# A change to a kernel

A Trainium2 kernel in raw Bass. Each change is traced through the code before it is run; then its result is given, and at the end why.

## The inputs

From the reference program:

~~~python
kernel_name = 'mk_cond_resid_d4_seqx_r4_aca9e0'
~~~

The reference program's inputs, by name, type and shape:

~~~text
x: float32 [64, 64, 512]
itok_B_1_198: int32 [64]
itok_B_0_7: int32 [64]
fside_8xS_0: float32 [8, 64]
L0_cond_weights: float32 [200, 64, 64]
L1_cond_weights: float32 [8, 64, 64]
L2_cond_weights: float32 [8, 64, 64]
L3_cond_Wg: float32 [512, 2048]
L3_cond_Wu: float32 [512, 2048]
L3_cond_Wd: float32 [2048, 512]
L3_cond_Ag: float32 [8, 512, 16]
L3_cond_Bg: float32 [8, 16, 2048]
L3_cond_Au: float32 [8, 512, 16]
L3_cond_Bu: float32 [8, 16, 2048]
L3_cond_Ad: float32 [8, 2048, 16]
L3_cond_Bd: float32 [8, 16, 512]
~~~

## The kernel

This version passes the check below. Parts that the changes do not touch are left out, as marked.

~~~python
from contextlib import ExitStack
import concourse.bass as bass
from concourse import mybir
F32 = mybir.dt.float32
F32R = mybir.dt.float32r
I32 = mybir.dt.int32
U32 = mybir.dt.uint32
ALU = mybir.AluOpType
ACT = mybir.ActivationFunctionType
P = 128
SAMPLES, C, T = 64, 64, 512
ADAPTERS, RANK = 8, 16
HIDDEN = 2048
KC = T // P
BLOCKS = HIDDEN // P
PAIRS = SAMPLES // 2
HALVES = 2
HPAIRS = PAIRS // HALVES
TP = 4
TILES = HPAIRS // TP
TOK = TP * P
STEPS = BLOCKS * TILES
BODY = 2 * TILES
TURNS = STEPS // BODY
CHUNKS = ((0, 512), (512, 1024), (1024, 1536), (1536, 1664))
WCOLS = CHUNKS[-1][1]
GATE, UP, DOWN, ADOWN = (lo for lo, _ in CHUNKS)
NCH = len(CHUNKS)
ACH = 2
ADAPTERS_IN = -1
FIRST_BLOCK = ((), (), (0, 1), (2, 3))
CONV = ACH + NCH * BLOCKS
DB = TP + 1
BCH = 4
BCOLS = BLOCKS * 2 * P // BCH
def cond_resid_kernel(nc, x, subject, adapter, w0_rows, w1_rows, w2_rows, bias_t, w_all, a_all, b_rows, bd_rows, out):
    b_table = nc.dram_tensor("b_table", (2 * P * BLOCKS, 2 * P), F32).ap()
    e_table = nc.dram_tensor("e_table", (ADAPTERS * C, C), F32).ap()
    x3_next = nc.dram_tensor("x3_next", (HPAIRS, P, T), F32).ap()
    with ExitStack() as ctx:
        def sb(name, shape, dt=F32):
            return ctx.enter_context(nc.sbuf_tensor(name, shape, dt))
        def bank(name):
            return ctx.enter_context(nc.psum_tensor(name, [P, 512], F32))
        def sem(name):
            return ctx.enter_context(nc.semaphore(name))
        xt_hi = sb("xt_hi", [P, KC, TILES * TOK], F32R)
        xt_lo = sb("xt_lo", [P, KC, TILES * TOK], F32R)
        acc = sb("acc", [P, HPAIRS, T])
        u = sb("u", [P, 2, TILES * TOK], F32R)
        vacc = sb("vacc", [P, TILES * TOK])
# ... lines 52 to 55 left out
        silu = sb("silu", [P, TOK])
        h = sb("h", [P, TOK])
        h_hi = sb("h_hi", [P, 2, TOK], F32R)
        h_lo = sb("h_lo", [P, 2, TOK], F32R)
        xn = sb("xn", [P, 2, T])
# ... lines 61 to 66 left out
        eb_hi = sb("eb_hi", [P, TP, C], F32R)
        eb_lo = sb("eb_lo", [P, TP, C], F32R)
# ... lines 69 to 74 stand in the diff
        bdn_hi = sb("bdn_hi", [P, T], F32R)
        bdn_lo = sb("bdn_lo", [P, T], F32R)
# ... lines 77 to 84 left out
        bias = sb("bias", [P, PAIRS])
# ... lines 86 to 92 left out
        idx_w = sb("idx_w", [P, PAIRS, 2], I32)
        idx_b0 = sb("idx_b0", [P, PAIRS], I32)
        idx_b = sb("idx_b", [P, 2, PAIRS], I32)
        idx_now = sb("idx_now", [P, 2], I32)
        pg = [bank(f"pg{i}") for i in range(2)]
        pu = [bank(f"pu{i}") for i in range(2)]
# ... lines 99 to 105 stand in the diff
        eb_four = [eb_raw[:, :, :], four(acc[:, 15, 0:TP * C]), four(acc[:, 15, TP * C:2 * TP * C]),
                   four(h[:, 0:TP * C]), eb_raw[:, :, :]]
        em_four = four(xn[:, 1, :])
        b_raws = [vacc[:, 0:BCOLS], vacc[:, BCOLS:2 * BCOLS],
                  acc[:, 8:10, :].rearrange("p j n -> p (j n)"), acc[:, 10:12, :].rearrange("p j n -> p (j n)")]
        b_parts = [[u[:, part, j * BCOLS:(j + 1) * BCOLS] for part in range(2)] for j in range(2)] \
            + [[xt[:, j, TOK:TOK + BCOLS] for xt in (xt_hi, xt_lo)] for j in range(2)]
        ints_in = sem("ints_in")
        e0_in = sem("e0_in")
        x_in = [sem(f"x_in{t}") for t in range(TILES)]
# ... lines 116 to 122 stand in the diff
        xn_in = [sem(f"xn_in{i}") for i in range(2)]
        y_out = [sem(f"y_out{t}") for t in range(TILES)]
        e_in = sem("e_in")
        e_tile_in = [sem(f"e_tile_in{t}") for t in range(TILES)]
        b_got_in = [sem(f"b_got_in{i}") for i in range(2)]
        consts = sem("consts")
        pool_step = sem("pool_step")
# ... lines 130 to 137 left out
        e_hi_done = sem("e_hi_done")
        e_lo_done = sem("e_lo_done")
        e_sum_done = sem("e_sum_done")
        e_mm = sem("e_mm")
        e_add = sem("e_add")
        e_masked = sem("e_masked")
        bd_hi_done = sem("bd_hi_done")
        bd_done = sem("bd_done")
        lx_hi = sem("lx_hi")
        lx_lo_p = sem("lx_lo_p")
        lx_lo_v = sem("lx_lo_v")
        layer_mm = sem("layer_mm")
        layer_add = sem("layer_add")
# ... lines 151 to 153 left out
        a_mm = sem("a_mm")
        ua_hi = sem("ua_hi")
        ua_done = sem("ua_done")
        sel_done = sem("sel_done")
        sel_mm = sem("sel_mm")
        u_done = sem("u_done")
        v_zero = sem("v_zero")
# ... lines 161 to 163 left out
        up_mm = sem("up_mm")
        silu_done = sem("silu_done")
        h_done = sem("h_done")
        h_hi_done = sem("h_hi_done")
        h_lo_done = sem("h_lo_done")
        down_mm = sem("down_mm")
        down_add = sem("down_add")
# ... lines 171 to 192 left out
        def downs(n): return n + 1
        def adds(n): return n + 1
        def comb(q):
            return q + (TILES + 1 - HPAIRS)
# ... lines 197 to 201 left out
        def lows(q):
            if isinstance(q, int) and q < HPAIRS:
                return q // 2 + 1
            return q + (HPAIRS // 2 - HPAIRS + 1)
        ua_parts = [(xn_hi[:, :], xn_lo[:, :]), (ya_hi[:, :], ya_lo[:, :])]
# ... lines 207 to 218 stand in the diff
                lo, hi = CHUNKS[c]
                if not isinstance(blk, int):
                    src = w_all[bass.ds(blk, 1), :, lo:hi].rearrange("a p n -> (a p) n")
                elif blk == ADAPTERS_IN:
                    src = a_all[:, lo:hi]
                else:
                    src = w_all[blk, :, lo:hi]
                sp.dma_start(w_raw[:, lo:hi], src).then_inc(raw_in[c], 16)
            def load_x(t):
                src = x[2 * TP * t:2 * TP * (t + 1)].rearrange("(q s) c t -> (s c) q t", s=2)
                sp.dma_start(acc[:, TP * t:TP * (t + 1), :], src).then_inc(x_in[t], 16)
            def load_b(j):
                sp.dma_start(b_raws[j], b_rows[:, j * BCOLS:(j + 1) * BCOLS]).then_inc(b_in[j], 16)
            def store_b(j):
                sp.wait_ge(b_lo_done, j + 1)
# ... lines 234 to 240 stand in the diff
            sp.dma_start(ea_four[0], w1_rows.rearrange("(j p) n -> p j n", p=P)).then_inc(e0_in, 16)
            sp.dma_start(eb_four[0], w2_rows.rearrange("(j p) n -> p j n", p=P)).then_inc(e0_in, 16)
            sp.dma_start(ints[:, 0, :], subject.partition_broadcast(P)).then_inc(ints_in, 16)
            sp.dma_start(ints[:, 1, :], adapter.partition_broadcast(P)).then_inc(ints_in, 16)
# ... lines 245 to 268 stand in the diff
            sp.wait_ge(e_sum_done, TILES)
            load_x(3)
            sp.wait_ge(bd_done, TILES)
            load_xn(HPAIRS, 0)
            load_xn(HPAIRS + 1, 1)
            def store_y(half, t):
                first = 2 * TP * (half * TILES + t)
                sp.wait_ge(y_add, half * HPAIRS + TP * (t + 1))
# ... lines 277 to 282 left out
            def after_conversion(half, i, k, last):
                blk = i * 2 + k // TILES
# ... lines 285 to 299 left out
            def body(half, i, last):
                for k in range(BODY):
# ... lines 302 to 313 left out
                    if half == 0 and k % TILES == TILES - 1:
# ... lines 315 to 319 left out
                        else:
                            dst = x3_next[bass.ds(blk, 1)].rearrange("a p t -> (a p) t")
# ... lines 322 to 325 left out
            for half in range(HALVES):
# ... lines 327 to 336 left out
                if half == 0:
                    sp.wait_ge(x3_out[1], TURNS * 16)
# ... lines 339 to 346 stand in the diff
            chain = [0]
            def link(ins):
                chain[0] += 1
                ins.then_inc(pool_step, 1)
                gp.wait_ge(pool_step, chain[0])
            gp.iota(p_int[:, 0:1], [[0, 1]], base=0, channel_multiplier=1).then_inc(consts, 1)
            gp.iota(r_int[:, :], [[1, RANK]], base=P, channel_multiplier=-1).then_inc(consts, 1)
# ... lines 354 to 356 left out
            def wait_before_gather(semaphore, value):
                gp.wait_ge(semaphore, value)
                gp.sem_inc(may_gather, 1)
            def gather_rows(dst, table, rows, semaphore):
                gp.indirect_dma_start(out=dst, out_offset=None, in_=table,
                                      in_offset=bass.IndirectOffsetOnAxis(ap=rows.bitcast(U32), axis=0)
                                      ).then_inc(semaphore, 16)
# ... lines 364 to 373 left out
            def gather_b(half, m, parity, slot):
                for j in range(TP):
                    q = half * HPAIRS + (m % TILES) * TP + j
                    gp.indirect_dma_start(
                        out=b_got[:, slot, j, :].bitcast(F32), out_offset=None, in_=b_table,
                        in_offset=bass.IndirectOffsetOnAxis(ap=idx_b[:, parity, q:q + 1].bitcast(U32), axis=0)
                    ).then_inc(b_got_in[slot], 16)
# ... lines 381 to 390 stand in the diff
                gp.tensor_tensor(bd_lo[:, 0:1, :], em_one[:, :, :], bd_hi[:, 0:1, :], ALU.subtract
                                 ).then_inc(bd_done, 1)
            def split_x(q, j, source, first_half):
                hi, lo = layer_in(j, first_half)
                gp.wait_ge(lx_hi, q + 1)
                gp.tensor_tensor(lo, source, hi, ALU.subtract).then_inc(lx_lo_p, 1)
            def next_block(parity, count):
                gp.tensor_scalar(idx_b[:, parity, :], idx_b[:, 1 - parity, :], 1.0, None, ALU.add
                                 ).then_inc(idx_next, 1)
                wait_before_gather(idx_next, count)
            def split_odd(t):
                for j in (1, 3):
                    split_x(t * TP + j, j, acc[:, t * TP + j, :], True)
            def step_lo(slot, n):
                gp.wait_ge(h_hi_done, n + 1)
# ... lines 406 to 437 stand in the diff
                        m = k + 3
                        if m % TILES == 0:
                            next_block((m // TILES) % 2, i * 2 + (BLOCKS * half + m // TILES + 1))
# ... lines 441 to 461 stand in the diff
                gather_tile(t + 1)
# ... lines 463 to 469 stand in the diff
        @block.scalar
        def _(act):
            def copy(dst, src):
                return act.activation(dst, src, ACT.Copy)
            def comb_in(e, n):
                act.wait_ge(e_t_done, e + 1)
# ... lines 476 to 482 stand in the diff
                    act.wait_ge(layer_mm, layers)
                em = em_four if n == TP else em_one
                copy(bd_hi[:, 0:n, :], em[:, 0:n, :]).then_inc(bd_hi_done, 1)
            def split_x(q, j, source, first_half):
                hi, _ = layer_in(j, first_half)
                copy(hi, source).then_inc(lx_hi, 1)
            def w_high(half, blk, c, slot):
                lo, hi = CHUNKS[c]
                act.wait_ge(raw_in[c], raw_loads(half, blk, c) * 16)
                copy(w_hi[:, slot, lo:hi], w_raw[:, lo:hi]).then_inc(w_hi_done, 1)
# ... lines 493 to 500 stand in the diff
            def products(half, t):
                g = half * TILES + t
                for m, psum in enumerate(tile_banks(t)[1]):
                    act.wait_ge(a_mm, g * 2 + m + 1)
                    if g:
                        act.wait_ge(sel_mm, g * TP)
                    if half:
                        act.wait_ge(layer_mm, PAIRS)
                    copy(ua_parts[m][0], psum[:, :]).then_inc(ua_hi, 1)
            def opening(events):
# ... lines 511 to 531 left out
            def step_silu(n, slot):
                act.wait_ge(gate_mm, n + 1)
                act.wait_ge(h_done, hs(n))
                act.activation(silu[:, :], pg[slot][:, :], ACT.Silu).then_inc(silu_done, 1)
            def step_hi(n, slot, first=False):
                act.wait_ge(h_done, hs(n + 1))
                if not first:
                    act.wait_ge(down_mm, downs((n - 1) * DB))
                copy(h_hi[:, slot, :], h[:, :]).then_inc(h_hi_done, 1)
            def v_high(half, t):
                cols = slice(t * TOK, (t + 1) * TOK)
# ... lines 543 to 571 stand in the diff
                            w_high(half + 1, 0, c, 0)
# ... lines 573 to 589 stand in the diff
            act.wait_ge(bdn_done, 1)
            act.sem_inc(silu_done, 1)
            for half in range(HALVES):
                if half:
                    for c in range(ACH):
                        act.wait_ge(up_mm, half * STEPS)
                        w_high(half, ADAPTERS_IN, c, 1)
# ... lines 597 to 609 stand in the diff
            v_high(HALVES - 1, TILES - 1)
        @block.vector
        def _(dve):
            chain = [0]
            def link(ins):
                chain[0] += 1
                ins.then_inc(dve_step, 1)
                dve.wait_ge(dve_step, chain[0])
# ... lines 618 to 622 left out
            def comb_in(e):
# ... lines 624 to 644 left out
            def comb_in_one(e):
                dve.wait_ge(e_in, (e - TILES) * 2 * 16)
                dve.wait_ge(bd_done, e - 1)
                masked(em_one, ea_one[:, :, C:2 * C], 1).then_inc(e_t_done, 1)
# ... lines 649 to 660 left out
            def w_low(half, blk, c, slot):
                lo, hi = CHUNKS[c]
                dve.wait_ge(w_hi_done, conv(half, blk, c))
                dve.tensor_tensor(w_lo[:, slot, lo:hi], w_raw[:, lo:hi], w_hi[:, slot, lo:hi],
                                  ALU.subtract).then_inc(w_done, 1)
            def add_layer(q, dst, psum, bias_col):
                dve.wait_ge(layer_mm, q + 1)
                dve.scalar_tensor_tensor(out=dst, in0=psum[:, :], scalar=bias_col, in1=dst,
                                         op0=ALU.add, op1=ALU.add).then_inc(layer_add, 1)
# ... lines 670 to 683 left out
            def selectors(half, t, pairs):
                g = half * TILES + t
                for j in pairs:
                    first = 2 * (half * HPAIRS + t * TP + j)
                    if g * TP + j >= 2:
                        dve.wait_ge(sel_mm, g * TP + j - 1)
                    dve.tensor_tensor(
                        sel[:, j % 2],
                        pattern[:, :, :].unsqueeze(2).to_broadcast([P, 2, 2, 4 * RANK]),
                        onehot[:, first:first + 2].unsqueeze(1).unsqueeze(3).to_broadcast([P, 2, 2, 4 * RANK]),
                        ALU.mult).then_inc(sel_done, 1)
            def select(half, t):
# ... lines 696 to 703 stand in the diff
                for m, psum in enumerate(tile_banks(t)[2]):
                    dve.tensor_tensor(
                        u[:, m, t * TOK:(t + 1) * TOK].rearrange("p (j s c) -> p j s c", j=TP, s=2),
                        psum[:, :].rearrange("p (j s c) -> p j s c", j=TP, s=2),
                        half_mask[:, :].unsqueeze(1).unsqueeze(3).to_broadcast([P, TP, 2, C]),
                        ALU.mult).then_inc(u_done, 1)
            def opening(events):
# ... lines 711 to 782 left out
            def step_h(n, slot, first=False):
                dve.wait_ge(up_mm, n + 1)
                dve.wait_ge(silu_done, silus(n + 1))
                if not first:
                    dve.wait_ge(h_lo_done, n)
                dve.tensor_tensor(h[:, :], silu[:, :], pu[slot][:, :], ALU.mult).then_inc(h_done, 1)
# ... lines 789 to 792 left out
            def v_mask(half, t):
                cols = slice(t * TOK, (t + 1) * TOK)
                first = 2 * (half * HPAIRS + t * TP)
                dve.wait_ge(down_add, adds(((half + 1) * STEPS - TILES + t + 1) * DB))
# ... lines 797 to 800 left out
            def finish(half, t):
                for j in range(TP):
# ... lines 803 to 843 stand in the diff
                        w_low(half + 1, 0, c, 0)
# ... lines 845 to 860 stand in the diff
            dve.wait_ge(bdn_hi_done, 1)
            dve.tensor_tensor(bdn_lo[:, :], silu[:, :], bdn_hi[:, :], ALU.subtract).then_inc(bdn_done, 1)
            dve.sem_inc(h_done, 1)
            dve.sem_inc(down_add, 1)
            for half in range(HALVES):
                if half:
                    for c in range(ACH):
                        w_low(half, ADAPTERS_IN, c, 1)
                    transpose(half, 0)
                    v_low(half - 1, TILES - 1)
# ... lines 871 to 884 stand in the diff
            v_low(HALVES - 1, TILES - 1)
            finish(HALVES - 1, TILES - 1)
        @block.tensor
        def _(pe):
# ... lines 889 to 896 left out
            def combine(e, n):
# ... lines 898 to 903 left out
            def layer(q, j, psum, first_half):
                hi, lo = layer_in(j, first_half)
                pe.wait_ge(lx_lo_v if first_half and q % 2 == 0 else lx_lo_p, lows(q))
                split_product(psum[:, :], [lambda c: bd_hi[:, j, :], lambda c: bd_lo[:, j, :]],
                              [lambda c: hi, lambda c: lo]).then_inc(layer_mm, 1)
            def layers(t):
                pe.wait_ge(bd_done, t + 1)
                for j in range(TP):
                    layer(t * TP + j, j, layer_bank[j], True)
# ... lines 913 to 934 left out
            def select(half, t):
                g = half * TILES + t
                pe.wait_ge(ua_done, (g + 1) * 2)
                for j in range(TP):
                    pe.wait_ge(sel_done, g * TP + j + 1)
                    for m, psum in enumerate(tile_banks(t)[2]):
                        for part in range(2):
                            ins = pe.matmul(psum[:, j * P:(j + 1) * P],
                                            sel[:, j % 2, part].rearrange("p s e -> p (s e)"),
# ... lines 944 to 950 stand in the diff
                if not (isinstance(n, int) and n % STEPS == 0):
                    pe.wait_ge(*((silu_done, silus(n - 1)), (h_done, hs(n - 1)))[m])
                split_product(psum[:, :],
                              [lambda c, w=w: w[:, wslot, base + c * P:base + (c + 1) * P] for w in (w_hi, w_lo)],
                              [lambda c, s=s: s[:, c, cols] for s in (xt_hi, xt_lo)],
# ... lines 956 to 967 stand in the diff
                    if b == 0:
                        pe.wait_ge(down_add, adds(n * DB))
# ... lines 970 to 977 stand in the diff
                    else:
                        j = b if b < 2 else b - 1
                        ins = split_product(pd[j % 2][:, :],
                                            [lambda c, s=s: s[:, slot, j * P:(j + 1) * P] for s in (h_hi, h_lo)],
                                            [lambda c, w=w: w[:, wslot, DOWN:DOWN + T] for w in (w_hi, w_lo)])
                    ins.then_inc(down_mm, 1)
            def finish(half, t):
                pe.wait_ge(v_done, half * TILES + t + 1)
                for j in range(TP):
                    q = t * TP + j
                    if j >= 2:
                        pe.wait_ge(y_add, half * HPAIRS + q - 1)
# ... lines 990 to 993 left out
            def opening(events):
                for what, m in events:
# ... lines 996 to 1009 stand in the diff
                    elif what == "products":
# ... lines 1011 to 1065 stand in the diff
                    transpose(half, 0)
                    products(half, 0)
                    pe.wait_ge(y_add, half * HPAIRS - TP)
                    finish(half - 1, TILES - 1)
# ... lines 1070 to 1088 stand in the diff
            pe.wait_ge(y_add, HALVES * HPAIRS - TP)
            finish(HALVES - 1, TILES - 1)
# ... lines 1091 to 1131 left out
~~~

## The check

Each version is built for the chip and then run in the instruction-level simulator with its race detector on. The run must end, and the outputs must be finite and agree with the reference within bounds. A version can fail by a data race, a semaphore race, a deadlock, NaN or inf, wrong values, a read of memory that it has not written, or a refusal by the build. The simulator fills memory that was never written with NaN and refuses most reads of bytes that still belong to an earlier tile.

## Change 1, to the kernel above

~~~diff
--- before.py
+++ after.py
@@ -69,6 +69,7 @@
         eb_raw = sb("eb_raw", [P, TP, C])
         e_sum = sb("e_sum", [P, TP, C])
         ea_one = sb("ea_one", [P, 1, P])
+        eb_one = sb("eb_one", [P, 1, C])
         em_one = sb("em_one", [P, 1, P])
         bd_hi = sb("bd_hi", [P, TP, P], F32R)
         bd_lo = sb("bd_lo", [P, TP, P], F32R)
@@ -99,7 +100,7 @@
         pd = [bank(f"pd{i}") for i in range(2)]
         pv = bank("pv")
         px = bank("px")
-        layer_bank = [pv, pd[0], pd[1], px]
+        layer_bank = [pd[0], pd[1], px, pv]
         def four(ap):
             return ap.rearrange("p (j n) -> p j n", j=TP)
         ea_four = [four(a) for a in (xn[:, 0, :], acc[:, 12, :], acc[:, 13, :], acc[:, 14, :], xn[:, 0, :])]
@@ -116,7 +117,7 @@
         b_in = [sem(f"b_in{i}") for i in range(BCH)]
         bdn_in = sem("bdn_in")
         raw_in = [sem(f"raw_in{c}") for c in range(NCH)]
-        b_out = [sem(f"b_out{i}") for i in range(2)]
+        b_out = [sem(f"b_out{i}") for i in range(BCH)]
         e_out = sem("e_out")
         x3_out = [sem(f"x3_out{i}") for i in range(2)]
         x3_in = [sem(f"x3_in{t}") for t in range(TILES)]
@@ -207,12 +208,11 @@
         def tile_banks(t):
             if t == 0:
                 return pg + pu, pg, pu
-            return [pd[0], pd[1], pv, px], pd, [px, pv]
-        OPENING = (("comb_in", 0), ("comb_out", 0), ("b", 0), ("b", 1), ("b", 2), ("b", 3), ("x", 0),
-                   ("comb_in", 1), ("comb_out", 1), ("layer", 0), ("x", 1), ("comb_in", 2), ("comb_out", 2), ("w", 0),
-                   ("transpose", 0), ("w", ADAPTERS_IN), ("layer", 1), ("x", 2), ("products", 0),
-                   ("comb_in", 3), ("comb_out", 3), ("select", 0))
-        AFTER_FIRST = (("layer", 2), ("x", 3), ("comb_in", 4), ("comb_out", 4))
+            return [pd[0], pd[1], px, pv], pd, [px, pv]
+        OPENING = (("comb_in", 0), ("comb_out", 0), ("b", 0), ("b", 1), ("w", 0), ("x", 0), ("b", 2), ("b", 3),
+                   ("w", ADAPTERS_IN), ("comb_in", 1), ("comb_out", 1), ("layer", 0), ("x", 1),
+                   ("transpose", 0), ("products", 0), ("comb_in", 2), ("comb_out", 2), ("select", 0))
+        EARLY = TILES - 1
         @block.sync
         def _(sp):
             def load_raw(half, blk, c):
@@ -234,7 +234,7 @@
                 table = b_table.rearrange("(g p k) n -> g p (k n)", g=2, k=BLOCKS)
                 for part in range(2):
                     sp.dma_start(table[part, :, j * BCOLS:(j + 1) * BCOLS],
-                                 b_parts[j][part].bitcast(F32)).then_inc(b_out[j % 2], 16)
+                                 b_parts[j][part].bitcast(F32)).then_inc(b_out[j], 16)
             def load_xn(q, slot):
                 src = (x[2 * q:2 * q + 2] if isinstance(q, int) else x[bass.ds(q * 2, 2)])
                 sp.dma_start(xn[:, slot, :], src.rearrange("s c t -> (s c) t")).then_inc(xn_in[slot], 16)
@@ -245,24 +245,25 @@
             for s in range(2):
                 sp.dma_start(bias_src[s * C:(s + 1) * C, :], bias_t).then_inc(ints_in, 16)
             load_b(0)
+            load_x(0)
             load_b(1)
-            load_x(0)
+            for c in range(NCH):
+                load_raw(0, 0, c)
+            sp.dma_start(silu[:, :], bd_rows).then_inc(bdn_in, 16)
+            sp.wait_ge(e_add, 1)
+            sp.dma_start(e_table.rearrange("(j p) n -> p j n", p=P), e_sum[:, :, :]).then_inc(e_out, 16)
             load_b(2)
             load_b(3)
-            sp.wait_ge(e_add, 1)
-            sp.dma_start(e_table.rearrange("(j p) n -> p j n", p=P), e_sum[:, :, :]).then_inc(e_out, 16)
-            load_x(1)
-            sp.wait_ge(e_tile_in[0], 2 * TP * 16)
-            for j in range(BCH):
-                store_b(j)
-            for c in range(NCH):
-                load_raw(0, 0, c)
-            sp.wait_ge(e_tile_in[1], 2 * TP * 16)
-            load_x(2)
-            sp.dma_start(silu[:, :], bd_rows).then_inc(bdn_in, 16)
             for c in range(ACH):
                 sp.wait_ge(w_done, conv(0, 0, c))
                 load_raw(0, ADAPTERS_IN, c)
+            load_x(1)
+            sp.wait_ge(e_tile_in[0], 2 * TP * 16)
+            store_b(0)
+            sp.wait_ge(e_tile_in[1], 2 * TP * 16)
+            for j in range(1, BCH):
+                store_b(j)
+            load_x(2)
             for c in range(ACH, NCH):
                 sp.wait_ge(w_done, conv(0, 0, c))
                 load_raw(0, 1, c)
@@ -339,8 +340,8 @@
                     load_x3(TILES - 1)
             for t in range(TILES):
                 sp.wait_ge(y_out[t], 2 * 16)
-            for s in range(2):
-                sp.wait_ge(b_out[s], 4 * 16)
+            for j in range(BCH):
+                sp.wait_ge(b_out[j], 2 * 16)
             sp.wait_ge(e_out, 16)
         @block.gpsimd
         def _(gp):
@@ -381,10 +382,10 @@
             def comb_in(e):
                 gp.wait_ge(e_hi_done, e + 1)
                 gp.tensor_tensor(et_lo[:, 0:1, :], em_one[:, :, :], et_hi[:, 0:1, :], ALU.subtract)
-                gp.tensor_tensor(eb_lo[:, 0:1, :], eb_raw[:, 0:1, :], eb_hi[:, 0:1, :], ALU.subtract
+                gp.tensor_tensor(eb_lo[:, 0:1, :], eb_one[:, :, :], eb_hi[:, 0:1, :], ALU.subtract
                                  ).then_inc(e_lo_done, 1)
                 gp.wait_ge(e_masked, e - 1)
-                gp.tensor_tensor(e_sum[:, 0:1, :], ea_one[:, :, 0:C], eb_raw[:, 0:1, :], ALU.add
+                gp.tensor_tensor(e_sum[:, 0:1, :], ea_one[:, :, 0:C], eb_one[:, :, :], ALU.add
                                  ).then_inc(e_sum_done, 1)
             def comb_out(e):
                 gp.wait_ge(bd_hi_done, e)
@@ -406,32 +407,57 @@
                 gp.tensor_tensor(h_lo[:, slot, :], h[:, :], h_hi[:, slot, :], ALU.subtract
                                  ).then_inc(h_lo_done, 1)
             def half_start(half):
-                if half == 0:
-                    for s in range(2):
-                        gp.wait_ge(b_out[s], 4 * 16)
                 gp.tensor_copy(idx_b[:, 0, :], idx_b0[:, :]).then_inc(idx_next, 1)
                 gp.wait_ge(idx_next, BLOCKS * half + 1)
                 if half:
                     gp.wait_ge(up_mm, half * STEPS)
+                else:
+                    gp.wait_ge(b_out[0], 2 * 16)
                 for m in range(2):
                     gather_b(half, m, 0, m)
                 if half:
                     clear_v(TILES - 1)
                 else:
                     gather_tile(3)
-                    split_odd(2)
-                step_lo(0, half * STEPS)
-                gather_b(half, 2, 0, 0)
-                if half == 0:
                     gather_tile(4)
-                    split_odd(3)
+                    for j in range(1, BCH):
+                        gp.wait_ge(b_out[j], 2 * 16)
+            def early_steps(half):
+                for t in range(EARLY):
+                    if half == 0 and t + 2 < TILES:
+                        split_odd(t + 2)
+                    step_lo(t % 2, half * STEPS + t)
+                    gp.wait_ge(up_mm, half * STEPS + t + 1)
+                    m = t + 2
+                    if m == TILES:
+                        next_block(1, BLOCKS * half + 2)
+                    gather_b(half, m, m // TILES, m % 2)
+                    if half == 0 and t < 2:
+                        pair_work(0, t)
             def clear_v(t):
                 gp.wait_ge(v_done, t + 1)
                 gp.memset(vacc[:, t * TOK:(t + 1) * TOK], 0.0).then_inc(v_zero, 1)
-            def body(half, i, last):
-                for k in range(BODY):
+            def pair_work(i, k):
+                c, slot = k % TILES, k // TILES
+                q = i * 2 + (HPAIRS + slot)
+                e = comb(q)
+                if c == 0:
+                    src = (idx_w[:, q, :] if isinstance(q, int)
+                           else idx_w[:, bass.ds(q, 1), :].rearrange("p a b -> p (a b)"))
+                    gp.tensor_copy(idx_now[:, :], src).then_inc(pool_step, 1)
+                    if not (isinstance(q, int) and q == HPAIRS):
+                        gp.wait_ge(e_sum_done, e)
+                    wait_before_gather(pool_step, i * 2 + (chain[0] + slot + 1))
+                    gather_rows(ea_one[:, 0, :], w0_rows, idx_now[:, 0:1], e_in)
+                    gather_rows(eb_one[:, 0, :], e_table, idx_now[:, 1:2], e_in)
+                elif c == 1:
+                    comb_in(e)
+                elif c == 2:
+                    split_x(q, 0, xn[:, slot, :], False)
+                    comb_out(e)
+            def body(half, i, last, start=0):
+                for k in range(start, BODY):
                     n = i * BODY + (half * STEPS + k)
-                    c, slot = k % TILES, k // TILES
                     if not (last and k == BODY - 1):
                         step_lo((k + 1) % 2, n + 1)
                     if not (last and k + 3 >= BODY):
@@ -441,21 +467,7 @@
                         wait_before_gather(up_mm, n + 2)
                         gather_b(half, m, (m // TILES) % 2, m % 2)
                     if half == 0:
-                        q = i * 2 + (HPAIRS + slot)
-                        e = comb(q)
-                        if c == 0:
-                            src = (idx_w[:, q, :] if isinstance(q, int)
-                                   else idx_w[:, bass.ds(q, 1), :].rearrange("p a b -> p (a b)"))
-                            gp.tensor_copy(idx_now[:, :], src).then_inc(pool_step, 1)
-                            gp.wait_ge(e_sum_done, e)
-                            wait_before_gather(pool_step, i * 2 + (chain[0] + slot + 1))
-                            gather_rows(ea_one[:, 0, :], w0_rows, idx_now[:, 0:1], e_in)
-                            gather_rows(eb_raw[:, 0, :], e_table, idx_now[:, 1:2], e_in)
-                        elif c == 1:
-                            comb_in(e)
-                        elif c == 2:
-                            split_x(q, 0, xn[:, slot, :], False)
-                            comb_out(e)
+                        pair_work(i, k)
                         if last and k > TILES:
                             clear_v(k - TILES - 1)
             for t in range(2):
@@ -463,7 +475,8 @@
                 split_odd(t)
             for half in range(HALVES):
                 half_start(half)
-                body(half, 0, False)
+                early_steps(half)
+                body(half, 0, False, start=EARLY - 1)
                 with gp.Fori(1, TURNS - 1) as i:
                     body(half, i, False)
                 body(half, TURNS - 1, True)
@@ -476,7 +489,7 @@
                 if not (isinstance(e, int) and e == 0):
                     act.wait_ge(e_mm, e)
                 copy(et_hi[:, 0:n, :], (em_four if n == TP else em_one)[:, 0:n, :])
-                copy(eb_hi[:, 0:n, :], eb_four[e] if n == TP else eb_raw[:, 0:n, :]).then_inc(e_hi_done, 1)
+                copy(eb_hi[:, 0:n, :], eb_four[e] if n == TP else eb_one[:, :, :]).then_inc(e_hi_done, 1)
             def comb_out(e, n, layers):
                 act.wait_ge(e_masked, e)
                 if not (isinstance(layers, int) and layers == 0):
@@ -493,8 +506,8 @@
             def transpose(half, t):
                 g = half * TILES + t
                 if g == 1:
-                    for s in range(2):
-                        act.wait_ge(b_out[s], 4 * 16)
+                    for j in range(2, BCH):
+                        act.wait_ge(b_out[j], 2 * 16)
                 for c, psum in enumerate(tile_banks(t)[0]):
                     act.wait_ge(tr_mm, g * KC + c + 1)
                     copy(xt_hi[:, c, t * TOK:(t + 1) * TOK], psum[:, :]).then_inc(xt_hi_done, 1)
@@ -543,29 +556,54 @@
                 act.wait_ge(v_masked, half * TILES + t + 1)
                 act.wait_ge(up_mm, (half + 1) * STEPS - TILES + t + 1)
                 copy(u[:, 0, cols], vacc[:, cols]).then_inc(v_hi_done, 1)
-            def body(half, i, last):
+            def pair_work(i, k):
+                c, slot = k % TILES, k // TILES
+                q = i * 2 + (HPAIRS + slot)
+                e = comb(q)
+                if c == 1:
+                    comb_in(e, 1)
+                elif c == 2:
+                    if isinstance(q, int) and q == HPAIRS:
+                        act.wait_ge(sel_mm, TILES * TP)
+                    act.wait_ge(layer_mm, q)
+                    act.wait_ge(xn_in[slot], i * 16 + 16)
+                    split_x(q, 0, xn[:, slot, :], False)
+                    comb_out(e, 1, q)
+            def first_block(half, k):
+                for c in FIRST_BLOCK[k]:
+                    act.wait_ge(a_mm, 2 * TILES * (half + 1))
+                    if half and c >= ACH:
+                        act.wait_ge(down_mm, downs(half * STEPS * DB))
+                    w_high(half, 1, c, 1)
+            def early_steps(half):
+                for t in range(EARLY):
+                    if half == 0 and t + 2 < TILES:
+                        opening((("x", t + 2),))
+                    step_silu(half * STEPS + t, t % 2)
+                    transpose(half, t + 1)
+                    step_hi(half * STEPS + t, t % 2, first=half * STEPS + t == 0)
+                    if half == 0 and t + 3 <= TILES:
+                        comb_in(t + 3, TP)
+                    products(half, t + 1)
+                    if half == 0 and t + 3 <= TILES:
+                        comb_out(t + 3, TP, (t + 2) * TP)
+                    first_block(half, t)
+                    if half == 0 and t < 2:
+                        pair_work(0, t)
+            def body(half, i, last, start=0):
                 first = isinstance(i, int) and i == 0
-                for k in range(BODY):
+                for k in range(start, BODY):
                     n = i * BODY + (half * STEPS + k)
                     c, slot = k % TILES, k // TILES
                     blk = i * 2 + slot
                     if last and k > TILES:
                         v_high(half, k - TILES - 1)
-                    if first and k + 2 < TILES:
-                        transpose(half, k + 2)
                     if not (last and k == BODY - 1):
                         step_silu(n + 1, (k + 1) % 2)
-                    if first and k + 2 < TILES:
-                        products(half, k + 2)
-                    if not (last and k == BODY - 1):
                         step_hi(n + 1, (k + 1) % 2)
                     if first and slot == 0:
-                        for ch in FIRST_BLOCK[k]:
-                            if half == 0 and ch == 0:
-                                act.wait_ge(a_mm, 2 * TILES)
-                            elif half:
-                                act.wait_ge(a_mm, 2 * TILES * HALVES)
-                            w_high(half, 1, ch, 1)
+                        if k >= EARLY:
+                            first_block(half, k)
                     elif not (last and (slot == 1 and half + 1 == HALVES)):
                         act.wait_ge(down_mm, downs((n - c) * DB))
                         if last and slot == 1:
@@ -573,17 +611,7 @@
                         else:
                             w_high(half, blk + 1, c, 1 - slot)
                     if half == 0:
-                        q = i * 2 + (HPAIRS + slot)
-                        e = comb(q)
-                        if c == 1:
-                            comb_in(e, 1)
-                        elif c == 2:
-                            if first and slot == 0:
-                                act.wait_ge(sel_mm, TILES * TP)
-                            act.wait_ge(layer_mm, q)
-                            act.wait_ge(xn_in[slot], i * 16 + 16)
-                            split_x(q, 0, xn[:, slot, :], False)
-                            comb_out(e, 1, q)
+                        pair_work(i, k)
             opening(OPENING)
             act.wait_ge(bdn_in, 16)
             copy(bdn_hi[:, :], silu[:, :]).then_inc(bdn_hi_done, 1)
@@ -597,13 +625,8 @@
                     transpose(half, 0)
                     v_high(half - 1, TILES - 1)
                     products(half, 0)
-                transpose(half, 1)
-                step_silu(half * STEPS, 0)
-                products(half, 1)
-                step_hi(half * STEPS, 0, first=True)
-                if half == 0:
-                    opening(AFTER_FIRST)
-                body(half, 0, False)
+                early_steps(half)
+                body(half, 0, False, start=EARLY - 1)
                 with act.Fori(1, TURNS - 1) as i:
                     body(half, i, False)
                 body(half, TURNS - 1, True)
@@ -696,8 +719,8 @@
                 g = half * TILES + t
                 selectors(half, t, (2, 3))
                 if g == 0:
-                    for s in range(2):
-                        dve.wait_ge(b_out[s], 4 * 16)
+                    for j in range(2):
+                        dve.wait_ge(b_out[j], 2 * 16)
                 if half:
                     dve.wait_ge(bdown_mm, (half - 1) * HPAIRS + TP * (t + 1))
                 dve.wait_ge(sel_mm, (g + 1) * TP)
@@ -803,41 +826,66 @@
                     q = t * TP + j
                     dve.wait_ge(bdown_mm, half * HPAIRS + q + 1)
                     dve.tensor_tensor(acc[:, q, :], pd[q % 2][:, :], acc[:, q, :], ALU.add).then_inc(y_add, 1)
-            def body(half, i, last):
+            def add_down(n, t):
+                for b in range(DB):
+                    dve.wait_ge(down_mm, downs(n * DB + (b + 1)))
+                    if b == 2:
+                        dst, psum = vacc[:, t * TOK:(t + 1) * TOK], pv
+                    else:
+                        j = b if b < 2 else b - 1
+                        dst, psum = acc[:, t * TP + j, :], pd[j % 2]
+                    dve.tensor_tensor(dst, psum[:, :], dst, ALU.add).then_inc(down_add, 1)
+            def pair_work(i, k):
+                c, slot = k % TILES, k // TILES
+                q = i * 2 + (HPAIRS + slot)
+                e = comb(q)
+                if c == 1:
+                    comb_in_one(e)
+                elif c == 2:
+                    comb_out(e, 1)
+                elif c == 3:
+                    dve.wait_ge(lx_lo_p, lows(q))
+                    add_layer(q, xn[:, slot, :], px,
+                              bias[:, q:q + 1] if isinstance(q, int) else bias[:, bass.ds(q, 1)])
+            def early_steps(half):
+                for t in range(EARLY):
+                    if half == 0:
+                        opening((("layer", t + 1),))
+                        if t + 2 < TILES:
+                            opening((("x", t + 2),))
+                    transpose(half, t + 1)
+                    step_h(half * STEPS + t, t % 2, first=half * STEPS + t == 0)
+                    if half == 0 and t + 3 <= TILES:
+                        comb_in(t + 3)
+                    products(half, t + 1)
+                    if half == 0 and t + 3 <= TILES:
+                        comb_out(t + 3, TP)
+                    if t == 0:
+                        dve.wait_ge(v_zero, 1 + half * TILES)
+                    add_down(half * STEPS + t, t)
+                    select(half, t + 1)
+                    for c in FIRST_BLOCK[t]:
+                        w_low(half, 1, c, 1)
+                    if half == 0 and t < 2:
+                        pair_work(0, t)
+            def body(half, i, last, start=0):
                 first = isinstance(i, int) and i == 0
-                for k in range(BODY):
+                for k in range(start, BODY):
                     n = i * BODY + (half * STEPS + k)
                     c, slot = k % TILES, k // TILES
                     blk = i * 2 + slot
                     if last and k > TILES:
                         v_low(half, k - TILES - 1)
-                    prepares = first and k + 2 < TILES
-                    if prepares:
-                        transpose(half, k + 2)
-                        products(half, k + 2)
                     if not (last and k == BODY - 1):
                         step_h(n + 1, (k + 1) % 2)
-                    if prepares:
-                        select(half, k + 2)
-                    for b in range(DB):
-                        dve.wait_ge(down_mm, downs(n * DB + (b + 1)))
-                        if b == 2:
-                            dst, psum = vacc[:, c * TOK:(c + 1) * TOK], pv
-                        else:
-                            j = b if b < 2 else b - 1
-                            dst, psum = acc[:, c * TP + j, :], pd[j % 2]
-                        dve.tensor_tensor(dst, psum[:, :], dst, ALU.add).then_inc(down_add, 1)
+                    if k >= start + (1 if start else 0):
+                        add_down(n, c)
                     if last and slot == 1:
                         v_mask(half, c)
-                    if half == 0 and first and k == 0:
-                        for j in range(TP):
-                            q = (TILES - 1) * TP + j
-                            if q % 2:
-                                dve.wait_ge(lx_lo_p, lows(q))
-                            add_layer(q, acc[:, q, :], layer_bank[j], bias[:, q:q + 1])
                     if first and slot == 0:
-                        for ch in FIRST_BLOCK[k]:
-                            w_low(half, 1, ch, 1)
+                        if k >= EARLY:
+                            for ch in FIRST_BLOCK[k]:
+                                w_low(half, 1, ch, 1)
                     elif not last or slot == 0:
                         w_low(half, blk + 1, c, 1 - slot)
                     elif half + 1 < HALVES:
@@ -845,16 +893,7 @@
                     if last and k > TILES:
                         finish(half, k - TILES - 1)
                     if half == 0:
-                        q = i * 2 + (HPAIRS + slot)
-                        e = comb(q)
-                        if c == 1:
-                            comb_in_one(e)
-                        elif c == 2:
-                            comb_out(e, 1)
-                        elif c == 3:
-                            dve.wait_ge(lx_lo_p, lows(q))
-                            add_layer(q, xn[:, slot, :], px,
-                                      bias[:, q:q + 1] if isinstance(q, int) else bias[:, bass.ds(q, 1)])
+                        pair_work(i, k)
             opening(OPENING[:2])
             tables()
             opening(OPENING[2:])
@@ -871,14 +910,8 @@
                     products(half, 0)
                     finish(half - 1, TILES - 1)
                     select(half, 0)
-                transpose(half, 1)
-                products(half, 1)
-                step_h(half * STEPS, 0, first=half == 0)
-                select(half, 1)
-                if half == 0:
-                    opening(AFTER_FIRST)
-                dve.wait_ge(v_zero, 1 + half * TILES)
-                body(half, 0, False)
+                early_steps(half)
+                body(half, 0, False, start=EARLY - 1)
                 with dve.Fori(1, TURNS - 1) as i:
                     body(half, i, False)
                 body(half, TURNS - 1, True)
@@ -944,7 +977,7 @@
                                             ua_parts[m][part][:, j * P:(j + 1) * P],
                                             start=(part == 0), stop=(part == 1))
                     ins.then_inc(sel_mm, 1)
-            def hidden(half, m, n, t, wslot, slot, blk, loads):
+            def hidden(half, m, n, t, wslot, slot, blk, loads, selections=0):
                 psum, base, done = ((pg[slot], GATE, gate_mm), (pu[slot], UP, up_mm))[m]
                 cols = slice(t * TOK, (t + 1) * TOK)
                 pe.wait_ge(w_done, conv(half, blk, m))
@@ -956,12 +989,14 @@
                               chunks=KC, close=False)
                 if m == 0:
                     pe.wait_ge(b_got_in[slot], loads)
+                if selections:
+                    pe.wait_ge(u_done, selections)
                 for j in range(TP):
                     ins = pe.matmul(psum[:, j * P:(j + 1) * P], b_got[:, slot, j, m * P:(m + 1) * P],
                                     u[:, m, t * TOK + j * P:t * TOK + (j + 1) * P],
                                     start=False, stop=(j == TP - 1))
                 ins.then_inc(done, 1)
-            def down(half, n, wslot, slot, blk, selections=0):
+            def down(half, n, wslot, slot, blk):
                 pe.wait_ge(h_lo_done, n + 1)
                 pe.wait_ge(w_done, conv(half, blk, NCH - 1))
                 for b in range(DB):
@@ -970,8 +1005,6 @@
                     elif b > 2:
                         pe.wait_ge(down_add, adds(n * DB + (b - 2)))
                     if b == 2:
-                        if selections:
-                            pe.wait_ge(u_done, selections)
                         ins = split_product(pv[:, :],
                                             [lambda c, w=w: w[:, wslot, ADOWN:ADOWN + P] for w in (w_hi, w_lo)],
                                             [lambda c, s=s: s[:, slot, :] for s in (h_hi, h_lo)])
@@ -996,14 +1029,10 @@
                     if what == "comb_out":
                         if m:
                             pe.wait_ge(e_add, m)
-                        if m >= 2:
-                            pe.wait_ge(layer_add, (m - 1) * TP)
-                        if m == TILES:
-                            pe.wait_ge(u_done, 2 * 2)
+                        if m == 2:
+                            pe.wait_ge(layer_add, TP)
                         combine(m, TP)
                     elif what == "layer":
-                        if m >= 2:
-                            pe.wait_ge(u_done, m * 2)
                         layers(m)
                     elif what == "transpose":
                         transpose(0, m)
@@ -1011,55 +1040,67 @@
                         products(0, m)
                     elif what == "select":
                         select(0, m)
-            def body(half, i, last):
-                first = isinstance(i, int) and i == 0
-                g0 = half * TILES
-                for k in range(BODY):
+            def early_steps(half):
+                g0, n0 = half * TILES, half * STEPS
+                for t in range(EARLY):
+                    n = n0 + t
+                    step = (half, n, t, 0, t % 2, 0, (n // 2 + 1) * TP * 16, (g0 + t + 1) * 2)
+                    if t:
+                        pe.wait_ge(down_add, adds(n * DB))
+                    if half == 0:
+                        if t == 0:
+                            pe.wait_ge(e_add, 3)
+                            pe.wait_ge(layer_add, TP)
+                        else:
+                            pe.wait_ge(u_done, (g0 + t + 1) * 2)
+                        layers(t + 1)
+                    hidden(step[0], 0, *step[1:])
+                    transpose(half, t + 1)
+                    hidden(step[0], 1, *step[1:])
+                    products(half, t + 1)
+                    if half == 0 and t + 3 <= TILES:
+                        pe.wait_ge(e_add, t + 3)
+                        combine(t + 3, TP)
+                    pe.wait_ge(ua_done, (g0 + t + 2) * 2)
+                    down(half, n, 0, t % 2, 0)
+                    if half == 0 and t + 3 <= TILES:
+                        pe.wait_ge(e_add, t + 4)
+                    pe.wait_ge(down_add, adds(n * DB + 3))
+                    select(half, t + 1)
+            def pair_work(i, k):
+                c, slot = k % TILES, k // TILES
+                q = i * 2 + (HPAIRS + slot)
+                if c == 2:
+                    pe.wait_ge(layer_add, q)
+                    combine(comb(q), 1)
+                elif c == 3:
+                    pe.wait_ge(e_add, comb(q) + 1)
+                    pe.wait_ge(bd_done, comb(q))
+                    layer(q, 0, px, False)
+            def body(half, i, last, start=0):
+                for k in range(start, BODY):
                     n = i * BODY + (half * STEPS + k)
-                    c, slot = k % TILES, k // TILES
-                    blk = i * 2 + slot
+                    slot = k // TILES
                     m = k + 1
                     nxt = (half, n + 1, m % TILES, (m // TILES) % 2, m % 2, i * 2 + m // TILES,
-                           i * (BODY * TP * 8) + ((half * STEPS + m) // 2 + 1) * TP * 16)
-                    prepares = first and k + 2 < TILES
-                    if prepares:
-                        pe.wait_ge(u_done, (g0 + k + 2) * 2)
-                        if k:
-                            pe.wait_ge(down_add, adds(n * DB))
-                        if half == 0 and k == 0:
-                            pe.wait_ge(e_add, TILES + 1)
-                        transpose(half, k + 2)
+                           i * (BODY * TP * 8) + ((half * STEPS + m) // 2 + 1) * TP * 16,
+                           (half * TILES + TILES) * 2 if start and k == start else 0)
                     if not (last and k == BODY - 1):
                         hidden(nxt[0], 0, *nxt[1:])
-                    if prepares:
-                        products(half, k + 2)
-                    if not (last and k == BODY - 1):
                         hidden(nxt[0], 1, *nxt[1:])
-                    if prepares:
-                        select(half, k + 2)
                     if last and k > TILES + 1:
                         pe.wait_ge(y_add, half * HPAIRS + TP * (k - TILES - 1))
-                    down(half, n, slot, k % 2, blk, (g0 + k + 3) * 2 if prepares else 0)
-                    if half == 0 and first and k == 0:
-                        pe.wait_ge(down_add, adds(DB))
-                        layers(TILES - 1)
+                    if not (start and k == start):
+                        down(half, n, slot, k % 2, i * 2 + slot)
                     if last and k > TILES:
                         pe.wait_ge(down_add, adds((n + 1) * DB))
                         finish(half, k - TILES - 1)
                     if half == 0:
-                        q = i * 2 + (HPAIRS + slot)
-                        if c == 2:
-                            pe.wait_ge(layer_add, q)
-                            combine(comb(q), 1)
-                        elif c == 3:
-                            pe.wait_ge(e_add, comb(q) + 1)
-                            pe.wait_ge(bd_done, comb(q))
-                            layer(q, 0, px, False)
+                        pair_work(i, k)
             pe.wait_ge(consts, 3)
+            pe.sem_inc(down_mm, 1)
             opening(OPENING)
-            pe.sem_inc(down_mm, 1)
             for half in range(HALVES):
-                g0 = half * TILES
                 if half:
                     pe.wait_ge(silu_done, silus(half * STEPS))
                     pe.wait_ge(h_done, hs(half * STEPS))
@@ -1070,19 +1111,8 @@
                     select(half, 0)
                     pe.wait_ge(y_add, half * HPAIRS)
                     pe.wait_ge(layer_add, PAIRS)
-                pe.wait_ge(u_done, (g0 + 1) * 2)
-                if half == 0:
-                    pe.wait_ge(e_add, TILES)
-                n0 = half * STEPS
-                first = (half, n0, 0, 0, 0, 0, (n0 // 2 + 1) * TP * 16)
-                transpose(half, 1)
-                hidden(first[0], 0, *first[1:])
-                products(half, 1)
-                hidden(first[0], 1, *first[1:])
-                select(half, 1)
-                if half == 0:
-                    opening(AFTER_FIRST)
-                body(half, 0, False)
+                early_steps(half)
+                body(half, 0, False, start=EARLY - 1)
                 with pe.Fori(1, TURNS - 1) as i:
                     body(half, i, False)
                 body(half, TURNS - 1, True)
~~~

### Trace

1. The hunks in order.
- `eb_one` [P,1,C] is added, 256 B per partition.
- `layer_bank` becomes pd0, pd1, px, pv, and `tile_banks` swaps px and pv for t>0.
- `b_out` grows from 2 to 4 semaphores, each waited at 2*16.
- `OPENING` now stops at comb_in/comb_out 2, `AFTER_FIRST` goes away, and `EARLY = 3` arrives.
- SP reorders its loads and stores.
- GpSimd gets `eb_one` in its single comb, a new `half_start`, `early_steps` and `pair_work`, and `body(start=2)`.
- ACT, DVE and PE get the same split. `u_done` moves from `down` into `hidden`, and `sem_inc(down_mm)` moves before `opening`.

2. Step bookkeeping. `body(half, 0, False, start=EARLY - 1)` starts at k=2. PE `early_steps` runs `hidden` and `down` for n=0,1,2. In `body` at k=2 PE issues hidden(3), and `if not (start and k == start)` skips down(2); k=3 issues down(3). On DVE, add_down runs early for 0,1,2, and `k >= start + 1` resumes at 3. step_h runs early for 0,1,2, then n+1=3 at k=2. `pair_work` runs early for k=0,1 and continues at 2. FIRST_BLOCK (), (), (0,1) runs early and (2,3) at k=3. At k=7 and in the Fori, start is 0, so the old pattern holds. The counts agree.

3. GpSimd gathers of b. The early part issues m=2,3,4 after up_mm 1,2,3. `body` at k=2 issues m=5 after up_mm n+2=4. Slot m%2 is free each time. `next_block(1, 2)` is called at m=4 in half 0, and in the old code at k=1 it was m=4 with count 2. It is called once, because k=2 gives m=5. This closes.

4. `b_out`. store_b issues two DMAs on `b_out[j]`, so 32 is the full total, and each wait is for 2*16. DVE select(0,0) waits for j=0,1, which are the u parts. ACT transpose g=1 waits for j=2,3, which are the xt columns TOK to TOK+1024. transpose(0) writes only columns 0:512. GpSimd waits for `b_out[0]` before gathers m=0,1 of block 0. Block columns are split by j, so BLOCKS/4 = 4 blocks live in store 0; m=0 and m=1 are in block 0. The other three waits precede m=4. This closes with `for j in range(1, BCH): gp.wait_ge(b_out[j], 2 * 16)`.

5. `down_mm` increment before opening. The waits downs(x)=x+1 count from that increment, and the later increments come from the same PE stream. Opening bumps no down_mm in the printed lines.

6. Banks in `early_steps`. Before layers(1), PE waits `e_add` 3 and `layer_add` TP. For t>0 it waits `down_add` adds(n*DB), and u_done for the previous select, which frees px and pv. select(t+1) waits adds(n*DB+3), that is, pv's add at b=2. Before layers(3) the same waits hold. The bank used by `combine` is in left-out lines. The `e_add` waits t+3 before combine and t+4 before select pair with it.

7. Storage borrowed by the combination tiles. The unchanged list is `eb_four = [eb_raw, acc 15 low, acc 15 high, four(h[:, 0:TP * C]), eb_raw]`. Index 3 is therefore h[:, 0:256]. ACT's comb_in(3) reads it: `copy(eb_hi[:, 0:n, :], eb_four[e] ...)`. The old OPENING held `("comb_in", 3), ("comb_out", 3)`, ahead of the first step_h. The new OPENING ends at 2. Does anything use h before e=3 is consumed now?

8. DVE at t=0, half 0, in order: opening layer 1, x 2, transpose(1), `step_h(half * STEPS + t, ...)`, and only then `comb_in(t + 3)` = comb_in(3). step_h writes `h[:, :]`, all 512 columns. ACT at t=0 does step_silu(0), transpose(1), step_hi(0), which copies h to h_hi, and then comb_in(3, TP), which copies h[:, 0:256] as the tile 3 table rows. GpSimd at t=0 does step_lo(0), which reads h.

9. When does the tile 3 data arrive? GpSimd issues gather_tile(1) and (2) in `for t in range(2)`, then gather_tile(3) in half_start, before early_steps and so before step_lo(0). The body of gather_tile is left out, but comb_in(3) reads h as e=3's second operand, so the gather feeding it must write there. It is an asynchronous DMA, and per the Trainium skill's DMA page only its completion semaphore says that it has landed. step_h(0) waits `up_mm` 1 and `silu_done`. With `first` true it has no h_lo wait. up_mm 1 needs `b_got_in[0]`, from gathers issued before gather_tile(3), and neither names e_tile_in[2]. PE's waits before hidden(0) and in it are e_add 3 (tiles e=0..2), layer_add, bd_done, the lx_lo_v and lx_lo_p counts of layers(1), w_done, b_got_in[0] and u_done. None requires gather 3 to have landed.

10. Could gather 3 be ordered before step_h by an earlier tile? Combs 0 to 2 finish before it and need only gathers 1 and 2. SP waits only e_tile_in[0] and [1] in the printed start. So the DMA write to h[:, 0:256] and the DVE write to h are unordered, as are the DMA write and the reads by step_hi(0) and step_lo(0). Even if the gather came first, step_h(0) would overwrite it and comb_in(3) would read silu*up. If it came after step_h, h_hi and h_lo could take table rows. No schedule gives both right values, since GpSimd issues the gather ahead of its own step_lo(0) read.

11. Tile 4 uses xn[:,0] and eb_raw. Both are free after e=0, and pair_work's gathers now use `eb_one`. comb_in(4) at t=1 reads eb_raw, untouched by step_h. This is why the new buffer was needed, while the h alias was left behind. `eb_one` is fp32 SBUF, and legal for the GpSimd subtract and the ACT copy.

12. Deadlock check for e=3. SP's load_x(3) waits e_sum_done 4, reached through comb 3 at t=0, and ACT needs x 3 only at t=1. PE combine(3) follows products(1), and ACT and DVE comb_in(3) precede their products(1). No cycle appears in the printed lines.

13. Weighing. The collision on h is structural: an unordered DMA write against DVE, ACT and GpSimd accesses of the same bytes in the first step of half 0. Wrong values would follow as well, but the race detector should meet the unordered accesses first. The forecast is a data race on `h`.

Verdict before the run: it fails with a data race (chance of passing: 4 in 100).

### Result

The version failed with a data race.

~~~text
RaceCondition: Single-core race (core 0)
WRITE(h) without proper synchronization with prior op WRITE(h) that updates e_tile_in2 to 80, but this WRITE only waited on e_tile_in2 >= 0. The prior op is SDMA packets on SWDGE queue 0 (qPoolDynamic) engines 0,1,2,3,4,5,6,7,8,9,10,11,12,13,14,15 (#28 on engine 0).
Prior Instruction I-524 :  PL DMACopy out=[dt.float32@h_set:[[512, 128], [1, 64]]] in=[dt.float32@e_table_set:[[64, 512], [1, 64]], dt.uint32@idx_w_set+17:[[64, 128], [1, 1]], R[Pool_last_index_522]] queue=qPoolDynamic mode=Copy oob_is_err=True cce_op=AluOpType.bypass single_packet=False ant_dge_precooked=False  update:S[e_tile_in2]+=16
Current Instruction I-2626 : DVE TensorTensor wait:S[silu_done]>=2 out=[dt.float32@h_set:[[512, 128], [1, 512]]] in=[dt.float32@silu_set:[[512, 128], [1, 512]], dt.float32@pu0_set:[[512, 128], [1, 512]]] op=AluOpType.mult  update:S[h_done]++1
~~~

## Trying a fix

Steps 7 to 10 found this. The message's prior write is a tile gather into the 64 leading columns of `h`, with `e_tile_in2`; the current one is the first `step_h`. A repair can give combination 3 storage that is free then: the low half of `acc` 15, behind combination 1's last read.

~~~diff
--- before.py
+++ after.py
@@ -106,5 +106,5 @@
         ea_four = [four(a) for a in (xn[:, 0, :], acc[:, 12, :], acc[:, 13, :], acc[:, 14, :], xn[:, 0, :])]
         eb_four = [eb_raw[:, :, :], four(acc[:, 15, 0:TP * C]), four(acc[:, 15, TP * C:2 * TP * C]),
-                   four(h[:, 0:TP * C]), eb_raw[:, :, :]]
+                   four(acc[:, 15, 0:TP * C]), eb_raw[:, :, :]]
         em_four = four(xn[:, 1, :])
         b_raws = [vacc[:, 0:BCOLS], vacc[:, BCOLS:2 * BCOLS],
@@ -413,4 +413,5 @@
                     gp.wait_ge(up_mm, half * STEPS)
                 else:
+                    gp.wait_ge(e_sum_done, 2)
                     gp.wait_ge(b_out[0], 2 * 16)
                 for m in range(2):
~~~

`h` is no longer borrowed. The wait for `e_sum_done` 2 puts gather 3 behind combination 1, which runs in the opening, and `load_x(3)` already waits for combination 3, so `acc` 15 stays free of x. No space is added and no cycle shows. The left-out bodies of `gather_tile` and `comb_in`, and later hazards that the first one hid, keep the risk. Chance of passing: 66 in 100.

The patched version failed with a data race.

~~~text
RaceCondition: Single-core race (core 0)
WRITE(acc) without proper synchronization with prior op READ(acc) which is Activation instruction #45, but this WRITE is only synchronized with Activation instructions through #42. The current op is SDMA packets on HWDGE queue of SP (qSPDynamicHW) engines 0,1,2,3,4,5,6,7,8,9,10,11,12,13,14,15 (#31 on engine 0).
Prior Instruction I-1634 : ACT Activation out=[dt.float32r@eb_hi_set:[[256, 128], [1, 256]]] in=[dt.float32@acc_set+7680:[[8192, 128], [1, 256]], 0, 1, 0] func=ActivationFunctionType.Copy  update:S[e_hi_done]++1
Current Instruction I-95 :  SP DMACopy wait:S[e_sum_done]>=4 out=[dt.float32@acc_set+6144:[[8192, 128], [512, 4], [1, 512]]] in=[dt.float32@x_set+786432:[[512, 128], [65536, 4], [1, 512]]] queue=qSPDynamicHW mode=Copy oob_is_err=True cce_op=AluOpType.bypass single_packet=False ant_dge_precooked=True  update:S[x_in3]+=16
~~~

### A second try, on top of the first

The first fault is gone, but the first patch fell short. The prior op is ACT's read of `acc` at 7680 = 15*512, 256 columns: `copy(eb_hi...)` on the storage now given to combination 3. The current op is `load_x(3)`, whose write starts at 6144 = 12*512 and covers four rows. It waits for `e_sum_done` 4, which orders ACT only through #42, while this copy is #45. So the sum does not stand behind the copy. While the rows lay in `h` this load did not touch them. The load needs a signal from the end of combination 3. `bd_done` is raised once per combination from 1 on, as `layers` counts it, so `TILES - 1` = 3 names combination 3; its output likely rests on both splits of the rows.

~~~diff
--- before.py
+++ after.py
@@ -269,4 +269,5 @@
                 load_raw(0, 1, c)
             sp.wait_ge(e_sum_done, TILES)
+            sp.wait_ge(bd_done, TILES - 1)
             load_x(3)
             sp.wait_ge(bd_done, TILES)
~~~

`bd_done` 3 follows the `comb_out` of combination 3, which comes after its matrix products and so after the copy. ACT, DVE and GpSimd first need this x tile at t=1, while combination 3 ends at t=0, so no cycle appears, and SP waits for `bd_done` 4 next anyway. What is left is a later fault in the reordered steps, banks or weight loads that the earlier stops hid. Chance of passing: 71 in 100.

The patched version passed the check.

The run confirms both edits together; it was not run on a chip. The patch cures both faults and keeps the change; `load_x(3)` may now start later.

The first try's "`load_x(3)` already waits for combination 3" is false: it waited for `e_sum_done` 4, not the copy. `e_sum_done` 2 likewise does not prove "combination 1's last read"; `split_odd(1)`'s `lx_hi` wait likely does. `bd_done` 1 would be firmer there.

## Why change 1 failed

The passing kernel had the same alias. There `("comb_in", 3), ("comb_out", 3)` stood in `OPENING`, ahead of the first `step_h`, and that order protected `h`.

The deciding rule is the Trainium skill's DMA page: only the full completion count says that the data has landed. On a chip (not run), a gather that lands first is overwritten before `comb_in(3)` reads it, and one that lands between `step_h` and the reads corrupts `h_hi` or `h_lo`.

The second fault came with the first patch. A load may overwrite borrowed rows only after every reader of them, on every engine, and a count raised by one compute reader speaks for another compute reader only where a wait, an explicit drain or the completion order of one engine ties them. `e_sum_done` speaks for the sum. ACT's copy for `eb_hi` is a second reader, and before the first patch combination 3's copy read `h`, outside the four `acc` rows that `load_x(3)` fills. `bd_done` is raised at the end of the combination in the printed `comb_out` of GpSimd; for combination 3 the lines that raise it are left out, so that it follows every reader there is inferred, and the passing run agrees.

The trace in hindsight. The forecast was right. Steps 7 to 10 decided it: the alias, the new order on DVE, and no wait on `e_tile_in[2]` before `step_h`. In step 10, "No schedule gives both right values" is false. A gather that lands after `step_hi(0)` and `step_lo(0)` have read `h`, and before `comb_in(3)` reads it, gives both right. Issuing the gather ahead of `step_lo(0)` does not fix when it lands. In step 2, "At k=7 and in the Fori, start is 0" is false for k=7 of the first `body`, where `start` is 2; the old pattern holds there because the skips that `start` adds apply only at k=2.

The body of `gather_tile` is left out, and step 9 inferred that the gather writes `h`; the message confirms this and the semaphore. Step 6 left the bank of `combine` open. The patched version keeps the banks of the change and shows no race there in the simulator.

To carry over. When a change moves the consumer of a borrowed buffer later, list every alias of that buffer and check that its owner's first write still follows both the gather's full completion count and the last read of the borrowed rows, or that the gather starts only after the owner's accesses that come before the loan and the owner's next write follows that count and that last read. Check the same for any storage that the rows are moved to, reader by reader.
